# A change to a kernel

A Trainium2 kernel in raw Bass. Each change is traced through the code before it is run; then its result is given, and at the end why.

## The inputs

From the reference program:

~~~python
kernel_name = 'mk_hybrid_d1_jaxref_r8_5ee010'
~~~

The reference program's inputs, by name, type and shape:

~~~text
L0_attn_a_tokens: float32 [8, 256, 128]
L0_attn_a_Wq: float32 [128, 256]
L0_attn_a_Wkv: float32 [128, 1280]
L0_attn_a_Wout: float32 [1024, 128]
L0_attn_b_W: float32 [32, 128]
L0_attn_b_b: float32 [32]
L0_ffn_gate_w: float32 [32, 128]
L0_ffn_expert_gate: float32 [32, 64, 128]
L0_ffn_expert_up: float32 [32, 64, 128]
L0_ffn_expert_down: float32 [32, 128, 64]
L0_ffn_shared_gate_w: float32 [64, 128]
L0_ffn_shared_up_w: float32 [64, 128]
L0_ffn_shared_down_w: float32 [128, 64]
~~~

## The kernel

This version passes the check below. Parts that the changes do not touch are left out, as marked.

~~~python
from contextlib import ExitStack
import numpy as np
import concourse.bass as bass
from concourse import mybir
F32 = mybir.dt.float32
F32R = mybir.dt.float32r
I32 = mybir.dt.int32
ALU = mybir.AluOpType
ACT = mybir.ActivationFunctionType
AX = mybir.AxisListType
P = 128
B, L, D = 8, 256, 128
T = B * L
NT = T // P
# ... lines 15 to 17 left out
NG = H // HG
NS = B * NG
E, I, TOPK, NGRP, TOPG = 32, 64, 8, 8, 4
EPG = E // NGRP
K = 32
CT = 4
CH = CT * P
NC = T // CH
NU = 2 * NC
NE = E // 2
NP = NE + 1
LAG = 4
RING = 5
# ... lines 31 to 48 left out
W2, W0, W1 = 5, 6, 7
G0, D0, MB = 1, 5, 0
# ... lines 51 to 56 left out
class Turns:
    def __init__(self):
        self.at = {}
        self.count = {MB: 0, W2: 0, W0: 0, W1: 0}
    def add(self, bank, *job):
        self.count[bank] += 1
        self.at[job] = (bank, self.count[bank])
def attention_turns(turns):
# ... lines 65 to 80 left out
    for k, job in enumerate(order):
        turns.add((W0, W1, W2)[k % 3], *job)
# ... lines 83 to 85 left out
    for k, job in enumerate(order):
        turns.add((W0, W1)[k % 2], *job)
def expert_turns(turns):
    for u in range(NU + 1):
        if u + 1 < NU:
            turns.add(MB, "px", u + 1)
            turns.add(MB, "pl", u + 1)
        if u:
            turns.add(MB, "fo", u - 1)
        if 2 <= u < NC + 2:
            turns.add(W1, "mx", u - 2)
            turns.add(W1, "ml", u - 2)
# ... lines 98 to 103 stand in the diff
    at, last = {}, {}
    for u in range(NU):
        for p in range(NE):
            bank = (UB[p % 2] if u == 0 else UB[((u - 1) * NE + p) % 3])
            at[u, p] = bank, last.get(bank)
            last[bank] = u * NP + p
    return at
def after(engine, semaphore, count):
    if count <= 0:
        return
    engine.wait_ge(semaphore, count)
def hybrid_layer(nc, x_in, wa_in, wo_in, wb_in, bb_in, gw_in, wf_in, sd_in, band, wdram, out):
    turns = Turns()
    attention_turns(turns)
    expert_turns(turns)
    up_bank = up_banks()
    with ExitStack() as ctx:
        def sb(name, shape, dt=F32):
            return ctx.enter_context(nc.sbuf_tensor(name, shape, dt))
        X = sb("X", [P, NT * D])
        ident = sb("ident", [P, P])
# ... lines 125 to 131 left out
        wout = sb("wout", [P, H * DV // P, D])
# ... lines 133 to 146 left out
        x32 = sb("x32", [P, CH])
        fxh0 = sb("fxh0", [P, CH], F32R)
        fxl0 = sb("fxl0", [P, CH], F32R)
# ... lines 150 to 163 left out
        wTs = sb("wTs", [E, CH])
        PS = ctx.enter_context(nc.psum_tensor("PS", [P, 8, 512], F32))
        Z = Sems(ctx, nc, "full0 full5 full6 full7 free0 free5 free6 free7")
        ld = Sems(ctx, nc, "in_x0 in_x in_wv0 in_wv1 in_wq in_wp in_wo in_wf0 in_wf1 in_sd in_gw in_wb in_bb zeroed")
        cs = Sems(ctx, nc, "id0 id half rid ind0 ind rm rf sel fpad zero sel1 sdz wah wal wfh wfl sdh sdl")
# ... lines 169 to 175 stand in the diff
            bank, k = turns.at[job]
            return Z(f"full{bank}"), k
        def freed(*job):
            bank, k = turns.at[job]
            return Z(f"free{bank}"), k
        def bank_of(*job):
            return turns.at[job][0]
        def free_of(*job):
            return Z(f"free{turns.at[job][0]}")
# ... lines 185 to 222 left out
        with ExitStack() as rest:
            def rb(name, shape, dt=F32):
                return rest.enter_context(nc.sbuf_tensor(name, shape, dt))
            wbc0 = rb("wbc0", [P, NE, CH])
            sil = rb("sil", [P, 2, CH])
            hb = rb("hb", [P, RING, CH])
            hh = rb("hh", [P, RING, CH], F32R)
            hl = rb("hl", [P, RING, CH], F32R)
            hhs = rb("hhs", [P, CH], F32R)
            oT = rb("oT", [P, CH])
            fxh1 = rb("fxh1", [P, CH], F32R)
            fxl1 = rb("fxl1", [P, CH], F32R)
            xm32 = rb("xm32", [P, CH])
            xnm = rb("xnm", [P, 2, CT, P])
            wbc1 = rb("wbc1", [P, NE, CH])
# ... lines 238 to 256 left out
        out_tiles = out.rearrange("(t p) d -> p t d", p=P)
        band_taps = band.rearrange("t (p q) -> p t q", q=BW + 1)
        band_rows = band[:, 0:P * BW].rearrange("t (p q) -> p t q", q=BW)
        def Xt(tile, n=1):
            return X[:, tile * D:(tile + n) * D]
        def pair(u, p):
# ... lines 263 to 268 stand in the diff
            sp.dma_start(X[:, 0:2 * D].rearrange("p (t d) -> p t d", d=D), x_tiles[:, 0:2, :]).then_inc(ld("in_x0"), 16)
            for name, cols in FIRST_WEIGHTS:
                sp.dma_start(wa[:, cols], wa_in[:, cols]).then_inc(ld(name), 16)
            sp.dma_start(X[:, 2 * D:NT * D].rearrange("p (t d) -> p t d", d=D), x_tiles[:, 2:NT, :]).then_inc(ld("in_x"), 16)
            sp.dma_start(wout[:, :, :], wo_in.rearrange("(k p) d -> p k d", p=P)).then_inc(ld("in_wo"), 16)
            sp.dma_start(gw[:, :], gw_in).then_inc(ld("in_gw"), 16)
            sp.dma_start(wb[:, :], wb_in).then_inc(ld("in_wb"), 16)
            sp.dma_start(bb[:, :], bb_in.partition_broadcast(P)).then_inc(ld("in_bb"), 16)
            for m in range(2):
                sp.dma_start(sdr[m * I:(m + 1) * I, :], sd_in).then_inc(ld("in_sd"), 16)
            def weight_piece(k):
                after(sp, cs("wfl"), k - 1)
                sp.dma_start(wfs[:, k % 2, :], wf_in[:, k * PC:(k + 1) * PC]).then_inc(ld(f"in_wf{k % 2}"), 16)
            weight_piece(0)
            weight_piece(1)
            sp.wait_ge(cs("zero"), 1)
            for t in range(NT):
                sp.dma_start(band_rows[:, t, :], zero[:, :]).then_inc(ld("zeroed"), 16)
            for k in range(2, PIECES):
                weight_piece(k)
            def spread_weights(u):
                sp.wait_ge(*freed("pc", u))
                for k in range(len(PARTS) - 1):
                    after(sp, F(f"bc{k}"), 32 * (u - 1))
                sp.dma_start(wdram[u % 2, :, :], wTs[:, :]).then_inc(F("wput"), 16)
                sp.wait_ge(F("wput"), 16 * (u + 1))
                after(sp, F("h"), pair(u - 1, 0))
                if u == 0:
                    sp.wait_ge(*full("g", B - 1, NQ - 1))
                    sp.wait_ge(A("n2v"), 2 * B)
                if u == 1:
                    sp.wait_ge(*freed("y", B - 1, 1))
                rows = wdram[u % 2, :, :].rearrange("(s m) t -> m s t", m=2)
                for k in range(len(PARTS) - 1):
                    a, b = PARTS[k], PARTS[k + 1]
                    if u == 0 and b == NE:
                        sp.wait_ge(cs("wfl"), PIECES)
                    for m in range(2):
                        sp.dma_start(wbc[u % 2][m * I:(m + 1) * I, a:b, :],
                                     rows[m, a:b, :].partition_broadcast(I)).then_inc(F(f"bc{k}"), 16)
            def store(c):
                sp.wait_ge(*freed("fo", NC + c))
                sp.dma_start(out_tiles[:, c * CT:(c + 1) * CT, :],
                             Xt(c * CT, CT).rearrange("p (t d) -> p t d", d=D)).then_inc(fin_out, 16)
            spread_weights(0)
            for u in range(NU):
                if u > NC:
# ... lines 316 to 323 stand in the diff
            g.memset(ident[:, :], 0.0).then_inc(cs("id0"), 1)
            g.memset(half[:, 0:1], 0.5).then_inc(cs("half"), 1)
            g.memset(half[:, 1:2], -0.5).then_inc(cs("half"), 1)
            g.iota(rowid[:, :], pattern=[[0, 1]], base=0, channel_multiplier=1).then_inc(cs("rid"), 1)
            pool.wait_ge(cs("id0"), 1)
            g.affine_select(out=ident[:, :], in_=ident[:, :], compare_op=ALU.not_equal, fill=1.0, base=0,
                            pattern=[[-1, P]], channel_multiplier=1).then_inc(cs("id"), 1)
            pool.wait_ge(cs("half"), 2)
            def inverse_deviation(r):
                pool.wait_ge(A("mv"), 2 * (r + 1))
                after(pool, A("xn"), 2 * r)
                g.tensor_scalar(veA[:, :], mvA[:, :, 1], LN_EPS, None, ALU.add).then_inc(A("ve"), 1)
# ... lines 336 to 355 left out
            def output_norms(q):
                pool.wait_ge(*freed("nt", q))
# ... lines 358 to 362 left out
            def last_output_norms(it):
                q = B - 1
                pool.wait_ge(*freed("nt", q))
                signal = A("sr") if it else A("sr_half")
                g.tensor_tensor(sr[:, it, :], n2o[:, it, :], half[:, 0:1].to_broadcast([P, H]), ALU.pow).then_inc(signal, 1)
# ... lines 368 to 373 left out
            def prep_deviation(u):
                pool.wait_ge(F("p_mv"), CT * (u + 1))
                after(pool, F("p_xn"), CT * u)
                g.tensor_scalar(ve[:, :], mv[:, :, 1], LN_EPS, None, ALU.add).then_inc(F("p_ve"), 1)
# ... lines 378 to 383 left out
            def prep_low(u):
                pool.wait_ge(*freed("px", u))
                g.tensor_tensor(fxl[u % 2][:, :], x32[:, :], fxh[u % 2][:, :].bitcast(F32), ALU.subtract).then_inc(F("p_xl"), 1)
# ... lines 387 to 410 left out
            def mix_deviation(c):
                pool.wait_ge(M("m_mv"), CT * (c + 1))
                after(pool, M("m_xn"), CT * c)
                g.tensor_scalar(mve[:, :], mmv[:, :, 1], LN_EPS, None, ALU.add).then_inc(M("m_ve"), 1)
# ... lines 415 to 419 left out
                g.tensor_tensor(mshift[:, :], mnmean[:, :], mrstd[:, :], ALU.mult).then_inc(M("m_sh"), 1)
            def hidden_low(u, p):
                n = pair(u, p)
                pool.wait_ge(F("hh"), n + 1)
                after(pool, F("dn"), n - RING + 1)
# ... lines 425 to 431 stand in the diff
                    if u == 0 and p == 2:
                        last_output_norms(0)
                    if u == 0 and p == 5:
                        last_output_norms(1)
                    if u == 0 and p == 6:
                        last_output_scales()
                    if p == (3 if u else 4) and u + 1 < NU:
                        prep_low(u + 1)
                    if p == 12 and 1 <= u <= NC:
                        mix_deviation(u - 1)
                    if p == 14 and u + 2 < NU:
                        prep_deviation(u + 2)
        @block.scalar
        def _(act):
            s = nc.scalar
            def first_weights_high(k):
                name, cols = FIRST_WEIGHTS[k]
                act.wait_ge(ld(name), 16)
                s.activation(wah[:, cols], wa[:, cols], ACT.Copy).then_inc(cs("wah"), 1)
            first_weights_high(0)
            first_weights_high(1)
            def tokens_high(n):
                act.wait_ge(*full("xT", n))
                if n:
                    act.wait_ge(*full("g", n - 1, NQ - 1))
                s.activation(xTh[:, :], PS[:, bank_of("xT", n), 0:L], ACT.Copy).then_inc(A("xTh"), 1)
            def keep_values(n, t, k):
                act.wait_ge(*full("v", n, t, k))
                after(act, A("av"), NG * (n - 1))
                s.activation(v[:, n % 2, t, k * 512:(k + 1) * 512], PS[:, bank_of("v", n, t, k), :],
                             ACT.Copy).then_inc(free_of("v", n, t, k), 1)
            def square_values(n, t):
                act.wait_ge(*freed("v", n, t, 0))
                act.wait_ge(*freed("v", n, t, 1))
                after(act, A("n2v"), 2 * n + t)
                s.activation(sqv[:, :], v[:, n % 2, t, :], ACT.Square).then_inc(A("sqv"), 1)
            def square_pairs(n, t):
                act.wait_ge(*full("qk", n, t))
                after(act, A("n2q"), 2 * (n - 1) + t + 1)
                s.activation(sqqk[:, t, :], PS[:, bank_of("qk", n, t), :], ACT.Square).then_inc(free_of("qk", n, t), 1)
            def keep_group(n, j):
                act.wait_ge(*full("g", n, j))
                after(act, A("S"), 2 * (NG * (n - 1) + (2 if j == 0 else NG)))
                s.activation(qk[:, j, :], PS[:, bank_of("g", n, j), :], ACT.Copy).then_inc(free_of("g", n, j), 1)
# ... lines 476 to 482 left out
            def keep_output(i):
                b, g = divmod(i, NG)
                act.wait_ge(A("av"), i + 1)
                if b >= 2:
                    act.wait_ge(*freed("F", b - 2, g))
                s.activation(Osb[:, b % 2, g, :], PS[:, O0, :], ACT.Copy).then_inc(A("Oc"), 1)
                if b >= 1:
                    act.wait_ge(*full("nb", b - 1))
                s.activation(sqO[:, g, :], PS[:, O0, :], ACT.Square).then_inc(A("sqO"), 1)
            def keep_norms(q):
                act.wait_ge(*full("nb", q))
                if q:
                    act.wait_ge(*full("nt", q - 1))
                s.activation(n2T[:, :], PS[:, bank_of("nb", q), 0:L], ACT.Copy).then_inc(free_of("nb", q), 1)
            def keep_factors(q):
                act.wait_ge(*full("ft", q))
                if q:
                    act.wait_ge(*full("F", q - 1, NG - 1))
                s.activation(FT[:, :], PS[:, bank_of("ft", q), 0:L], ACT.Copy).then_inc(free_of("ft", q), 1)
# ... lines 502 to 504 left out
            def weight_high(k):
                act.wait_ge(ld(f"in_wf{k % 2}"), 16 * (k // 2 + 1))
                s.activation(wfh[:, k * PC:(k + 1) * PC], wfs[:, k % 2, :], ACT.Copy).then_inc(cs("wfh"), 1)
            def prep_normalise(u, tiles=range(CT)):
                act.wait_ge(F("p_sh"), u + 1)
                if u:
                    act.wait_ge(*full("px", u - 1))
# ... lines 512 to 514 left out
            def prep_tokens(u):
                act.wait_ge(*full("px", u))
                after(act, F("p_xl"), u)
                if u:
                    act.wait_ge(*full("pl", u - 1))
                s.activation(x32[:, :], PS[:, bank_of("px", u), :], ACT.Copy).then_inc(F("p_x32"), 1)
                s.activation(fxh[u % 2][:, :], PS[:, bank_of("px", u), :], ACT.Copy).then_inc(free_of("px", u), 1)
            def prep_scores(u):
                act.wait_ge(*full("pl", u))
                s.activation(th0[:, :], PS[:, bank_of("pl", u), 0:CT * E], ACT.Tanh, scale=0.5).then_inc(free_of("pl", u), 1)
                act.wait_ge(*freed("pl", u))
                after(act, F("p_ms"), u)
                s.activation(sc[:, :], th0[:, :], ACT.Copy, bias=0.5, scale=0.5).then_inc(F("p_sc"), 1)
            def prep_weights(u):
                act.wait_ge(*full("pc", u))
                after(act, F("wput"), 16 * u)
                s.activation(wTs[:, :], PS[0:E, bank_of("pc", u), :], ACT.Copy).then_inc(free_of("pc", u), 1)
# ... lines 532 to 536 left out
            square_values(0, 0)
# ... lines 538 to 541 left out
            square_values(0, 1)
# ... lines 543 to 548 left out
            for b in range(B):
# ... lines 550 to 556 left out
                if more:
                    keep_values(n, 0, 0)
                    keep_values(n, 0, 1)
                if b:
                    keep_norms(q)
# ... lines 562 to 570 stand in the diff
                weight_high(NG * b + 1)
                if b == B - 2:
                    prep_tokens(0)
                if last:
                    prep_weights(0)
# ... lines 576 to 592 left out
                if b == 0:
                    act.wait_ge(ld("in_sd"), 32)
                    s.activation(wfh[:, WSD:WSD + P], sdr[:, :], ACT.Copy).then_inc(cs("sdh"), 1)
# ... lines 596 to 599 left out
            def gate(u, p):
                n = pair(u, p)
                act.wait_ge(F("G"), n + 1)
                rows = P if p < NE else I
                after(act, F("h"), n - 1)
                s.activation(sil[0:rows, n % 2, :], PS[0:rows, G0 + n % 2, :], ACT.Silu).then_inc(F("silu"), 1)
            def hidden_high(u, p):
                n = pair(u, p)
                act.wait_ge(F("h"), n + 1)
                if p < NE:
                    after(act, F("dn"), n - RING + 1)
                    s.activation(hh[:, n % RING, :], hb[:, n % RING, :], ACT.Copy).then_inc(F("hh"), 1)
                else:
                    after(act, F("dn"), pair(u - 1, NE) + 1)
                    s.activation(hhs[0:I, :], hb[0:I, n % RING, :], ACT.Copy).then_inc(F("hh"), 1)
            def keep_sum(u):
                act.wait_ge(F("dn"), pair(u, NE) + 1)
                if u:
                    act.wait_ge(*full("fo", u - 1))
                s.activation(oT[:, :], PS[:, D0, :], ACT.Copy).then_inc(F("oT"), 1)
            def mix_normalise(c, tiles):
                act.wait_ge(M("m_sh"), c + 1)
                if c >= 2:
                    act.wait_ge(*full("mo", c - 2))
                for t in tiles:
                    s.activation(xnm[:, c % 2, t, :], Xt(c * CT + t), ACT.Identity, bias=mshift[:, t:t + 1],
                                 scale=mrstd[:, t:t + 1]).then_inc(M("m_xn"), 1)
            def mix_put(c):
                act.wait_ge(M("m_w"), c + 1)
                act.wait_ge(ld("zeroed"), 16 * NT)
                for t in range(CT):
                    s.dma_start(band_taps[:, c * CT + t:c * CT + t + 1, 0:K], wS[:, c % 2, t:t + 1, :]).then_inc(M("m_put"), 16)
            def mix_get(c):
                act.wait_ge(M("m_put"), 16 * CT * (c + 1))
                if c:
                    act.wait_ge(*full("mu", c - 1))
                s.dma_start(band4[:, :, :], band_rows[:, c * CT:(c + 1) * CT, :]).then_inc(M("m_get"), 16)
            def mix_tokens(c):
                act.wait_ge(*full("mx", c))
                if c:
                    act.wait_ge(*full("ml", c - 1))
                s.activation(xm32[:, :], PS[:, bank_of("mx", c), :], ACT.Copy).then_inc(free_of("mx", c), 1)
# ... lines 642 to 645 left out
            def mix_band(c):
                act.wait_ge(*full("mb", c))
                if c:
                    act.wait_ge(*full("mo", c - 1))
                s.activation(bs1[:, :, :], PS[:, bank_of("mb", c), :].rearrange("p (t l) -> p t l", t=CT),
                             ACT.Copy).then_inc(free_of("mb", c), 1)
            for u in range(NU):
                first = u == 0
                for p in range(NP):
                    if p == LAG - 1 and u:
                        keep_sum(u - 1)
# ... lines 657 to 659 left out
                    elif u:
                        hidden_high(u - 1, NE)
                    if first:
                        if p == 0:
                            keep_norms(B - 1)
                        if p == 2:
# ... lines 666 to 672 stand in the diff
                    if u + 1 < NU:
                        if p in (0, 1) and not first:
                            prep_normalise(u + 1, range(p * CT // 2, (p + 1) * CT // 2))
                        if p == (3 if first else 2):
                            prep_tokens(u + 1)
                        if p == (5 if first else 4):
                            prep_scores(u + 1)
                        if p == (15 if first else 13):
                            prep_weights(u + 1)
                    if 2 <= u < NC + 2:
                        if p == 3:
# ... lines 684 to 697 stand in the diff
            dve.wait_ge(cs("rid"), 1)
            v_.tensor_scalar(rowm[:, :], rowid[:, :], HG - 1, None, ALU.bitwise_and).then_inc(cs("rm"), 1)
            dve.wait_ge(cs("rm"), 1)
            v_.tensor_copy(rowf[:, :], rowm[:, :]).then_inc(cs("rf"), 1)
            dve.wait_ge(cs("rf"), 1)
# ... lines 703 to 705 left out
            def token_stats(r):
                if r == 1:
                    dve.wait_ge(ld("in_x"), 16)
                for t in range(2):
                    v_.bn_stats(stA[:, t, :], Xt(2 * r + t)).then_inc(A("stats"), 1)
# ... lines 711 to 714 left out
            def normalise(r):
                dve.wait_ge(A("rstd"), r + 1)
                if r:
                    dve.wait_ge(*full("xT", r - 1))
                for t in range(2):
                    v_.tensor_scalar(xnA[:, t, :], Xt(2 * r + t), mvA[:, t, 0:1], rsA[:, t:t + 1],
                                     ALU.subtract, ALU.mult).then_inc(A("xn"), 1)
            def tokens_low(n):
                dve.wait_ge(A("xTh"), n + 1)
                v_.tensor_tensor(xTl[:, :], PS[:, bank_of("xT", n), 0:L], xTh[:, :].bitcast(F32),
                                 ALU.subtract).then_inc(free_of("xT", n), 1)
            def value_norms(n, t):
                dve.wait_ge(A("sqv"), 2 * n + t + 1)
                v_.tensor_reduce(n2[:, n % 3, t, 2 * H:3 * H], sqv[:, :].rearrange("p (h d) -> p h d", d=DV),
                                 AX.X, ALU.add).then_inc(A("n2v"), 1)
            def pair_norms(n, t):
                dve.wait_ge(*freed("qk", n, t))
                v_.tensor_reduce(n2[:, n % 3, t, 0:2 * H], sqqk[:, t, :].rearrange("p (h d) -> p h d", d=DK),
                                 AX.X, ALU.add).then_inc(A("n2q"), 1)
# ... lines 734 to 739 left out
            def squares(i):
                if i >= NS:
                    return
                for f in range(2):
                    dve.wait_ge(A("relu"), 2 * i + f + 1)
                    after(dve, A("av"), i - 1)
                    v_.scalar_tensor_tensor(aT[:, i % 2, 2 * f:2 * f + 2, :], PS[:, S0 + 2 * f:S0 + 2 * f + 2, :], 0.0,
                                            rl[:, f, :, :], ALU.max, ALU.mult).then_inc(A("a"), 1)
            def gather_norms(q):
                dve.wait_ge(*full("nt", q))
# ... lines 750 to 753 left out
            def output_factors(q):
# ... lines 755 to 764 left out
                if q:
                    dve.wait_ge(*full("ft", q - 1))
# ... lines 767 to 771 left out
                v_.tensor_tensor(low, by_group, high, ALU.subtract).then_inc(A("f"), 1)
            def scale_output(q, g):
                dve.wait_ge(*full("F", q, g))
                if q:
                    dve.wait_ge(*full("y", q - 1, 1))
                dve.wait_ge(A("Oc"), NG * q + g + 1)
                v_.tensor_tensor(OTs[:, g, :], Osb[:, q % 2, g, :], PS[:, bank_of("F", q, g), :],
                                 ALU.mult).then_inc(free_of("F", q, g), 1)
            def add_attention(q, it):
                dve.wait_ge(*full("y", q, it))
                v_.tensor_tensor(Xt(2 * q + it), Xt(2 * q + it), PS[:, bank_of("y", q, it), 0:P], ALU.add).then_inc(
                    free_of("y", q, it), 1)
            def weight_low(k):
                dve.wait_ge(cs("wfh"), k + 1)
                v_.tensor_tensor(wfl[:, k * PC:(k + 1) * PC], wfs[:, k % 2, :], wfh[:, k * PC:(k + 1) * PC].bitcast(F32),
                                 ALU.subtract).then_inc(cs("wfl"), 1)
            def prep_stats(u):
                if u < NC:
                    dve.wait_ge(*freed("y", 2 * u + 1, 1))
                else:
                    dve.wait_ge(*freed("mo", u - NC))
                for t in range(CT):
                    v_.bn_stats(stats[:, t, :], Xt((u % NC) * CT + t)).then_inc(F("p_stats"), 1)
# ... lines 795 to 798 left out
            def group_scores(u):
                dve.wait_ge(F("p_sc"), u + 1)
                v_.tensor_reduce(gs[:, :, 0:NGRP], sc[:, :].rearrange("p (t g e) -> p t g e", t=CT, e=EPG), AX.X,
                                 ALU.add).then_inc(F("p_gs"), 1)
# ... lines 803 to 822 left out
            def choose_experts(u):
# ... lines 824 to 826 left out
                v_.tensor_reduce(ws[:, :], m8[:, :, :], AX.X, ALU.add).then_inc(F("p_ws"), 1)
            def combine(u):
                dve.wait_ge(F("p_mr"), CT * (u + 1))
                v_.tensor_tensor(wsel[:, :, :], ms[:, :, :], mr[:, :, :], ALU.subtract).then_inc(F("p_wsel"), 1)
                dve.wait_ge(F("p_ws"), u + 1)
                v_.reciprocal(winv[:, :], ws[:, :]).then_inc(F("p_winv"), 1)
                dve.wait_ge(F("p_winv"), u + 1)
                dve.wait_ge(F("p_wsel"), u + 1)
                if u:
                    dve.wait_ge(*full("pc", u - 1))
                v_.scalar_tensor_tensor(comb[:, :, :], winv[:, :].unsqueeze(2).to_broadcast([P, CT, E]), 1e12, wsel[:, :, :],
                                        ALU.min, ALU.mult).then_inc(F("p_comb"), 1)
# ... lines 839 to 846 left out
            def first_weights_low(k):
                cols = FIRST_WEIGHTS[k][1]
                dve.wait_ge(cs("wah"), k + 1)
                v_.tensor_tensor(wal[:, cols], wa[:, cols], wah[:, cols].bitcast(F32), ALU.subtract).then_inc(cs("wal"), 1)
# ... lines 851 to 882 left out
            squares(0)
# ... lines 884 to 887 left out
            for b in range(B):
# ... lines 889 to 897 left out
                squares(NG * b + 1)
# ... lines 899 to 912 left out
                squares(NG * b + 2)
                if more:
                    value_norms(n, 0)
                    clear_norms(n, 0)
                if b == B - 4:
                    prep_stats(0)
                if more:
# ... lines 920 to 928 stand in the diff
                squares(NG * b + 4)
                if n + 1 < B:
                    tokens_low(n + 1)
                if b == 0:
                    dve.wait_ge(cs("sdh"), 1)
                    v_.tensor_tensor(wfl[0:I, WSD:WSD + P], sdr[0:I, :], wfh[0:I, WSD:WSD + P].bitcast(F32),
                                     ALU.subtract).then_inc(cs("sdl"), 1)
                if r >= 0:
                    add_attention(r, 1)
# ... lines 938 to 941 left out
            def hidden(u, p):
                n = pair(u, p)
                dve.wait_ge(F("silu"), n + 1)
                if p < NE:
                    bank = up_bank[u, p][0]
                    dve.wait_ge(F("U"), u * NE + p + 1)
                    v_.tensor_tensor(PS[:, bank, :], sil[:, n % 2, :], PS[:, bank, :], ALU.mult).then_inc(F("t"), 1)
                    dve.wait_ge(F("t"), u * NE + p + 1)
                    part = next(k for k in range(len(PARTS) - 1) if p < PARTS[k + 1])
                    dve.wait_ge(F(f"bc{part}"), 32 * (u + 1))
                    after(dve, *low_of(n - RING))
                    v_.tensor_tensor(hb[:, n % RING, :], PS[:, bank, :], wbc[u % 2][:, p, :], ALU.mult).then_inc(F("h"), 1)
                else:
                    after(dve, *low_of(n - RING))
                    v_.tensor_tensor(hb[0:I, n % RING, :], sil[0:I, n % 2, :], PS[I:P, G0 + n % 2, :],
                                     ALU.mult).then_inc(F("h"), 1)
            def shared_low(u):
                dve.wait_ge(F("hh"), pair(u, NE) + 1)
                v_.tensor_tensor(hhs[I:P, :], hb[0:I, pair(u, NE) % RING, :], hhs[0:I, :].bitcast(F32),
                                 ALU.subtract).then_inc(F("hls"), 1)
            def add_experts(u):
                c = u % NC
                dve.wait_ge(*full("fo", u))
                v_.tensor_tensor(Xt(c * CT, CT), Xt(c * CT, CT), PS[:, bank_of("fo", u), :], ALU.add).then_inc(
                    free_of("fo", u), 1)
            def mix_stats(c):
                dve.wait_ge(*freed("fo", c))
                for t in range(CT):
                    v_.bn_stats(mstats[:, t, :], Xt(c * CT + t)).then_inc(M("m_stats"), 1)
# ... lines 971 to 974 left out
            def mix_logits(c):
                dve.wait_ge(*full("ml", c))
                v_.tensor_tensor(lb[:, :, :], PS[:, bank_of("ml", c), 0:CT * K].rearrange("p (t k) -> p t k", t=CT),
                                 bb[:, :].unsqueeze(1).to_broadcast([P, CT, K]), ALU.add).then_inc(free_of("ml", c), 1)
                dve.wait_ge(*freed("ml", c))
# ... lines 980 to 982 left out
                v_.tensor_tensor(ls[:, :, :], lb[:, :, :], mx[:, :].unsqueeze(2).to_broadcast([P, CT, K]),
                                 ALU.subtract).then_inc(M("m_ls"), 1)
            def mix_weights(c):
                dve.wait_ge(M("m_e"), c + 1)
                v_.tensor_reduce(es[:, :], ee[:, :, :], AX.X, ALU.add).then_inc(M("m_es"), 1)
# ... lines 988 to 993 left out
            def mix_halo(c):
                dve.wait_ge(*full("mu", c))
                if c:
                    dve.wait_ge(*full("mo", c - 1))
                v_.tensor_copy(bs2[:, :, :], PS[0:K, bank_of("mu", c), 0:CT // 2 * P].rearrange("p (t l) -> p t l", l=P)).then_inc(
                    free_of("mu", c), 1)
            def add_mix(c):
                dve.wait_ge(*full("mo", c))
                v_.tensor_tensor(Xt(c * CT, CT), Xt(c * CT, CT), PS[:, bank_of("mo", c), :], ALU.add).then_inc(
                    free_of("mo", c), 1)
            scale_output(B - 2, 2)
            scale_output(B - 2, 3)
            for u in range(NU):
                first = u == 0
                for p in range(NP):
                    hidden(u, p)
                    if p == 0 and u:
                        shared_low(u - 1)
                    if first:
                        if p == 0:
                            prep_stats(1)
                        if p == 2:
# ... lines 1016 to 1037 stand in the diff
                    if u + 1 < NU:
                        if p == (6 if first else 5):
                            group_scores(u + 1)
                        if p == 7:
                            choose_groups(u + 1)
                        if p == (9 if first else 8):
                            mask_scores(u + 1)
                        if p == (10 if first else 9):
                            choose_experts(u + 1)
                        if p == (12 if first else 10):
                            combine(u + 1)
                    if p == 6 and u:
                        add_experts(u - 1)
                    if p == 12 and 1 <= u <= NC:
# ... lines 1052 to 1059 stand in the diff
                return nc.tensor.matmul(o, w, m, start=start, stop=stop)
            def split3(o, wh_, wl_, mh_, ml_, start=True, stop=True):
                mm(o, wh_, mh_, start, False)
                mm(o, wh_, ml_, False, False)
                return mm(o, wl_, mh_, False, stop)
            filled = {MB: 0, W2: 0, W0: 0, W1: 0}
            def turn(*job):
                bank, k = turns.at[job]
                filled[bank] += 1
                assert filled[bank] == k, (job, bank, k, filled[bank])
                after(pe, Z(f"free{bank}"), k - 1)
                return bank, Z(f"full{bank}")
            def transpose_tokens(n):
                pe.wait_ge(A("xn"), 2 * (n + 1))
                bank, done = turn("xT", n)
                for t in range(2):
                    last = nc.tensor.transpose(PS[:, bank, t * P:(t + 1) * P], xnA[:, t, :], ident[:, :])
                last.then_inc(done, 1)
# ... lines 1078 to 1080 left out
            def values(n, t, k):
                bank, done = turn("v", n, t, k)
                by_token(n, t, W_V + 512 * k, bank).then_inc(done, 1)
            def pairs(n, t):
                bank, done = turn("qk", n, t)
                by_token(n, t, W_QK, bank).then_inc(done, 1)
            def group(n, j):
                bank, done = turn("g", n, j)
# ... lines 1089 to 1092 left out
                last.then_inc(done, 1)
            def score(i):
# ... lines 1095 to 1098 left out
                pe.wait_ge(*freed("g", b, jq))
                pe.wait_ge(*freed("g", b, 1))
# ... lines 1101 to 1121 left out
            def norms(q):
                pe.wait_ge(A("sqO"), NG * (q + 1))
                bank, done = turn("nb", q)
# ... lines 1125 to 1128 left out
                last.then_inc(done, 1)
            def transpose_norms(q):
                pe.wait_ge(*freed("nb", q))
                bank, done = turn("nt", q)
                for it in range(2):
                    last = nc.tensor.transpose(PS[:, bank, it * P:(it + 1) * P], n2T[:, it * P:(it + 1) * P], ident[:, :])
                last.then_inc(done, 1)
            def transpose_factors(q):
                pe.wait_ge(A("f"), q + 1)
                bank, done = turn("ft", q)
                for it in range(2):
                    last = nc.tensor.transpose(PS[:, bank, it * P:(it + 1) * P], Fpad[:, it, :], ident[:, :])
                last.then_inc(done, 1)
            def spread_factors(q, pair_of_groups):
                pe.wait_ge(*freed("ft", q))
                groups = (2 * pair_of_groups, 2 * pair_of_groups + 1)
                turns_of = [turn("F", q, g) for g in groups]
                for s in range(2):
                    for g, (bank, done) in zip(groups, turns_of):
                        rows = slice(SLOT * g, SLOT * (g + 1))
                        last = mm(PS[:, bank, s * L:(s + 1) * L], sel[rows, s, :], FT[rows, :], True, True)
                        if s == 1:
                            last.then_inc(done, 1)
            def project(q, it):
                for g in range(NG):
                    pe.wait_ge(*freed("F", q, g))
                bank, done = turn("y", q, it)
                nk = H * DV // P
                for k in range(nk):
                    last = mm(PS[:, bank, 0:P], OTs[:, k // 2, (k % 2) * L + it * P:(k % 2) * L + (it + 1) * P], wout[:, k, :],
                              k == 0, k == nk - 1)
                last.then_inc(done, 1)
            def prep_transpose(u):
                pe.wait_ge(F("p_xn"), CT * (u + 1))
                bank, done = turn("px", u)
                for t in range(CT):
                    last = nc.tensor.transpose(PS[:, bank, t * P:(t + 1) * P], xnp[:, t, :], ident[:, :])
                last.then_inc(done, 1)
            def prep_logits(u):
                pe.wait_ge(F("p_x32"), u + 1)
                bank, done = turn("pl", u)
                for t in range(CT):
                    last = mm(PS[:, bank, t * E:(t + 1) * E], x32[:, t * P:(t + 1) * P], gw[:, :], True, True)
                last.then_inc(done, 1)
            def prep_combine(u):
                pe.wait_ge(F("p_comb"), u + 1)
                bank, done = turn("pc", u)
                for t in range(CT):
                    last = nc.tensor.transpose(PS[0:E, bank, t * P:(t + 1) * P], comb[:, t, :], ident[:, :])
                last.then_inc(done, 1)
            pe.wait_ge(cs("id"), 1)
            transpose_tokens(0)
            pe.wait_ge(*freed("xT", 0))
# ... lines 1182 to 1199 left out
            for b in range(B):
# ... lines 1201 to 1205 left out
                if more:
                    pe.wait_ge(*freed("xT", n))
# ... lines 1208 to 1248 left out
            def gate_up(u, p):
# ... lines 1250 to 1254 left out
                if p == NE:
                    cols = slice(WS0, WS0 + P)
                    split3(PS[:, G0 + n % 2, :], wfh[:, cols], wfl[:, cols], xh_, xl_).then_inc(F("G"), 1)
                    return
                cols = slice(WG0 + p * P, WG0 + (p + 1) * P)
                split3(PS[:, G0 + n % 2, :], wfh[:, cols], wfl[:, cols], xh_, xl_).then_inc(F("G"), 1)
# ... lines 1261 to 1265 left out
                if bank == W0 and used is None:
                    pe.wait_ge(Z(f"free{W0}"), turns.count[W0])
                cols = slice(WU0 + p * P, WU0 + (p + 1) * P)
                split3(PS[:, bank, :], wfh[:, cols], wfl[:, cols], xh_, xl_).then_inc(F("U"), 1)
            def down(u, p):
                n = pair(u, p)
                pe.wait_ge(*low_of(n))
                if p == 0:
                    after(pe, F("oT"), u)
                    if u == 0:
                        pe.wait_ge(Z(f"free{W2}"), turns.count[W2])
                if p < NE:
                    cols = slice(WD0 + p * P, WD0 + (p + 1) * P)
                    split3(PS[:, D0, :], wfh[:, cols], wfl[:, cols], hh[:, n % RING, :], hl[:, n % RING, :],
                           start=p == 0, stop=False).then_inc(F("dn"), 1)
                else:
                    cols = slice(WSD, WSD + P)
                    mm(PS[:, D0, :], wfh[:, cols], hhs[:, :], False, False)
                    mm(PS[:, D0, :], wfl[:, cols], hhs[:, :], False, True).then_inc(F("dn"), 1)
            def transpose_sum(u):
                pe.wait_ge(F("oT"), u + 1)
                bank, done = turn("fo", u)
                for t in range(CT):
                    last = nc.tensor.transpose(PS[:, bank, t * P:(t + 1) * P], oT[:, t * P:(t + 1) * P], ident[:, :])
                last.then_inc(done, 1)
            def mix_transpose(c):
                pe.wait_ge(M("m_xn"), CT * (c + 1))
                bank, done = turn("mx", c)
                for t in range(CT):
                    last = nc.tensor.transpose(PS[:, bank, t * P:(t + 1) * P], xnm[:, c % 2, t, :], ident[:, :])
                last.then_inc(done, 1)
            def mix_logits(c):
                pe.wait_ge(*freed("mx", c))
                bank, done = turn("ml", c)
                for t in range(CT):
                    last = mm(PS[:, bank, t * K:(t + 1) * K], xm32[:, t * P:(t + 1) * P], wb[:, :], True, True)
                last.then_inc(done, 1)
            def mix_bands(c):
                pe.wait_ge(M("m_get"), 16 * (c + 1))
                bank, done = turn("mb", c)
                for t in range(CT):
                    last = nc.tensor.transpose(PS[:, bank, t * P:(t + 1) * P], band4[:, t, 0:P], ident[:, :])
                last.then_inc(done, 1)
            def mix_halo(c):
                bank, done = turn("mu", c)
                for j in range(CT // 2):
                    last = nc.tensor.transpose(PS[0:K, bank, j * P:(j + 1) * P], band4[:, 2 * j, P:BW], ident[:, :])
                last.then_inc(done, 1)
            def mix_apply(c):
                pe.wait_ge(*freed("mb", c))
                pe.wait_ge(*freed("mu", c))
                bank, done = turn("mo", c)
# ... lines 1318 to 1322 left out
                last.then_inc(done, 1)
# ... lines 1324 to 1328 left out
            for u in range(NU):
                pe.wait_ge(F("p_xl"), u + 1)
                first = u == 0
                for p in range(NP):
                    n = pair(u, p)
                    if n >= LAG and p != LAG:
                        down(*divmod(n - LAG, NP))
# ... lines 1336 to 1338 left out
                    if first:
                        if p == 0:
                            spread_factors(B - 2, 1)
                            norms(B - 1)
                        if p == 1:
                            project(B - 2, 0)
                        if p == 2:
# ... lines 1346 to 1359 stand in the diff
                        if p == (3 if first else 2):
                            prep_transpose(u + 1)
                        if p == (5 if first else 4):
                            prep_logits(u + 1)
                        if p == (14 if first else 12):
                            prep_combine(u + 1)
                    if p == 6 and u:
                        transpose_sum(u - 1)
# ... lines 1368 to 1381 stand in the diff
           L0_ffn_shared_down_w):
    def c(a):
        return np.ascontiguousarray(a)
    wq = np.asarray(L0_attn_a_Wq)
    wkv = np.asarray(L0_attn_a_Wkv).reshape(D, H, DK + DV)
    wk, wv = wkv[:, :, :DK], wkv[:, :, DK:]
    slots = np.zeros((2 * NQ, D, HG, 2, DK), np.float32)
    for g in range(NG):
        heads = slice(HG * g, HG * (g + 1))
        slots[WQ_G[g], :, :, g % 2] = wq.reshape(D, H, DK)[:, heads]
        slots[WK_G[g // 2], :, :, g % 2] = wk[:, heads]
    wa = np.concatenate([slots.transpose(1, 0, 2, 3, 4).reshape(D, 2 * NQ * P), wq, wk.reshape(D, H * DK), wv.reshape(D, H * DV)], axis=1)
    eg = np.asarray(L0_ffn_expert_gate).transpose(2, 0, 1).reshape(D, E * I)
    eu = np.asarray(L0_ffn_expert_up).transpose(2, 0, 1).reshape(D, E * I)
    ed = np.asarray(L0_ffn_expert_down).reshape(NE, 2, D, I).transpose(1, 3, 0, 2).reshape(2 * I, NE * D)
    sg = np.asarray(L0_ffn_shared_gate_w).T
    su = np.asarray(L0_ffn_shared_up_w).T
    return {
        "x": c(np.asarray(L0_attn_a_tokens).reshape(T, D)),
# ... lines 1401 to 1408 left out
def kernel(**inputs):
# ... lines 1410 to 1415 left out
    band = nc.dram_tensor("band_dram", (NT, P * (BW + 1)), F32, kind="Internal").ap()
    wdram = nc.dram_tensor("w_dram", (2, E, CH), F32, kind="Internal").ap()
    out = nc.dram_tensor("out_dram", (T, D), F32, kind="ExternalOutput").ap()
    hybrid_layer(nc, *args, band, wdram, out)
    r = run_bass_kernel_spmd(nc, [{f"{n}_dram": arrays[n] for n in INPUTS}], core_ids=[0])
    return r.results[0]["out_dram"].reshape(B, L, D)
~~~

## The check

Each version is built for the chip and then run in the instruction-level simulator with its race detector on. The run must end, and the outputs must be finite and agree with the reference within bounds. A version can fail by a data race, a semaphore race, a deadlock, NaN or inf, wrong values, a read of memory that it has not written, or a refusal by the build. The simulator fills memory that was never written with NaN and refuses most reads of bytes that still belong to an earlier tile.

## Change 1, to the kernel above

~~~diff
--- before.py
+++ after.py
@@ -98,6 +98,8 @@
             turns.add(W1, "mb", u - 2)
             turns.add(MB, "mu", u - 2)
             turns.add(W1, "mo", u - 2)
+        if u == NU:
+            turns.add(W1, "fo_b", NU - 1)
         if u + 1 < NU:
             turns.add(MB, "pc", u + 1)
 def up_banks():
@@ -169,7 +171,7 @@
         A = Sems(ctx, nc, "stats mv ve rstd xn xTh vraw sqv n2v n2q nm nm_v rr vi vc0 vc vp S relu a av Oc sqO "
                           "sr sr_half n th nmx rec f1 ff fhi f")
         F = Sems(ctx, nc, "p_stats p_mv p_ve p_nm p_rstd p_sh p_xn p_x32 p_xl p_th p_sc p_gs p_g8 p_gr p_gm p_gsel p_ms p_m8 p_mr "
-                          "p_ws p_wsel p_winv p_comb wput bc0 bc1 bc2 bc3 bc4 bc5 G U silu t h hh hl hls dn oT")
+                          "p_ws p_wsel p_winv p_comb wput bc0 bc1 bc2 bc3 bc4 bc5 G U silu t h hh hl hl_last hls dn oT oT_b")
         M = Sems(ctx, nc, "m_stats m_mv m_ve m_nm m_rstd m_sh m_xn m_mx m_ls m_e m_es m_er m_w m_put m_get m_bs2")
         fin_out = ctx.enter_context(nc.semaphore("out_written"))
         def full(*job):
@@ -263,6 +265,8 @@
             return u * NP + p
         def low_of(n):
             u, p = divmod(n, NP)
+            if n == NU * NP - 2:
+                return F("hl_last"), 1
             return (F("hl"), u * NE + p + 1) if p < NE else (F("hls"), u + 1)
         @block.sync
         def _(sp):
@@ -316,8 +320,10 @@
                     store(u - NC - 1)
                 if u + 1 < NU:
                     spread_weights(u + 1)
-            store(NC - 1)
-            sp.wait_ge(fin_out, 16 * NC)
+            sp.wait_ge(*freed("fo", NU - 1))
+            sp.dma_start(out_tiles[:, NT - CT:NT - CT // 2, :],
+                         Xt(NT - CT, CT // 2).rearrange("p (t d) -> p t d", d=D)).then_inc(fin_out, 16)
+            sp.wait_ge(fin_out, 16 * (NC + 1))
         @block.gpsimd
         def _(pool):
             g = nc.gpsimd
@@ -425,7 +431,7 @@
                 g.tensor_tensor(hl[:, n % RING, :], hb[:, n % RING, :], hh[:, n % RING, :].bitcast(F32),
                                 ALU.subtract).then_inc(F("hl"), 1)
             for u in range(NU):
-                for p in range(NE):
+                for p in range(NE if u < NU - 1 else NE - 1):
                     hidden_low(u, p)
                     if u == 0 and p == 0:
                         prep_deviation(1)
@@ -562,9 +568,9 @@
                 weight_high(NG * b)
                 relu(NG * b + 2)
                 if more:
-                    square_values(n, 0)
                     keep_values(n, 1, 0)
                     keep_values(n, 1, 1)
+                    square_values(n, 0)
                 keep_output(NG * b + 1)
                 if more:
                     square_values(n, 1)
@@ -666,7 +672,7 @@
                             prep_normalise(1)
                         if p == 8:
                             tanh_norms(B - 1)
-                        if p == 10:
+                        if p == 11:
                             keep_factors(B - 1)
                     if 2 <= u < NC + 2 and p == 0:
                         mix_tokens(u - 2)
@@ -684,14 +690,20 @@
                             mix_exp(u - 2)
                         if p == 5:
                             mix_put(u - 2)
-                        if p == 8:
+                        if p == 7:
                             mix_get(u - 2)
-                        if p == 12:
+                        if p == 11:
                             mix_band(u - 2)
                     if 1 <= u <= NC and p in (15, 16):
                         mix_normalise(u - 1, range((p - 15) * CT // 2, (p - 14) * CT // 2))
             hidden_high(NU - 1, NE)
-            keep_sum(NU - 1)
+            act.wait_ge(F("dn"), NU * NP)
+            act.wait_ge(*full("fo", NU - 2))
+            s.activation(oT[:, 0:CH // 2], PS[:, D0, 0:CH // 2], ACT.Copy).then_inc(F("oT"), 1)
+            s.activation(oT[:, CH // 2:CH], PS[:, D0, CH // 2:CH], ACT.Copy).then_inc(F("oT_b"), 1)
+            act.wait_ge(*freed("fo_b", NU - 1))
+            s.dma_start(out_tiles[:, NT - CT // 2:NT, :],
+                        Xt(NT - CT // 2, CT // 2).rearrange("p (t d) -> p t d", d=D)).then_inc(fin_out, 16)
         @block.vector
         def _(dve):
             v_ = nc.vector
@@ -920,9 +932,9 @@
                     value_norms(n, 1)
                     clear_norms(n, 1)
                 weight_low(NG * b + 1)
-                squares(NG * b + 3)
                 if r >= 0:
                     add_attention(r, 0)
+                squares(NG * b + 3)
                 if b:
                     output_factors(q)
                 weight_low(NG * b + 2)
@@ -1016,22 +1028,23 @@
                             gather_norms(B - 1)
                         if p == 8:
                             output_factors(B - 1)
-                        if p == 11:
+                        if p == 12:
                             scale_output(B - 1, 0)
                             scale_output(B - 1, 1)
-                        if p == 13:
+                        if p == 14:
                             scale_output(B - 1, 2)
                             scale_output(B - 1, 3)
                         if p in (1, 3):
                             add_attention(B - 2, p // 2)
-                        if p in (15, 16):
-                            add_attention(B - 1, p - 15)
+                        if p == 16:
+                            add_attention(B - 1, 0)
+                            add_attention(B - 1, 1)
                     if 2 <= u < NC + 2:
                         if p == 2:
                             mix_logits(u - 2)
                         if p == 4:
                             mix_weights(u - 2)
-                        if p == 11:
+                        if p == 10:
                             mix_halo(u - 2)
                         if p == 13:
                             add_mix(u - 2)
@@ -1052,8 +1065,19 @@
                         mix_stats(u - 1)
                     if p == 14 and u + 2 < NU:
                         prep_stats(u + 2)
+            n = pair(NU - 1, NE - 1)
+            dve.wait_ge(F("hh"), n + 1)
+            dve.wait_ge(F("dn"), n - RING + 1)
+            v_.tensor_tensor(hl[:, n % RING, :], hb[:, n % RING, :], hh[:, n % RING, :].bitcast(F32),
+                             ALU.subtract).then_inc(F("hl_last"), 1)
             shared_low(NU - 1)
-            add_experts(NU - 1)
+            h = CT // 2
+            dve.wait_ge(*full("fo", NU - 1))
+            v_.tensor_tensor(Xt(NT - CT, h), Xt(NT - CT, h), PS[:, bank_of("fo", NU - 1), 0:h * P], ALU.add).then_inc(
+                free_of("fo", NU - 1), 1)
+            dve.wait_ge(*full("fo_b", NU - 1))
+            v_.tensor_tensor(Xt(NT - h, h), Xt(NT - h, h), PS[:, bank_of("fo_b", NU - 1), 0:h * P], ALU.add).then_inc(
+                free_of("fo_b", NU - 1), 1)
         @block.tensor
         def _(pe):
             def mm(o, w, m, start, stop):
@@ -1346,14 +1370,15 @@
                             transpose_norms(B - 1)
                         if p == 3:
                             project(B - 2, 1)
-                        if p == 10:
+                        if p == 11:
                             transpose_factors(B - 1)
-                        if p == 11:
+                        if p == 12:
                             spread_factors(B - 1, 0)
-                        if p == 13:
+                        if p == 14:
                             spread_factors(B - 1, 1)
-                        if p in (15, 16):
-                            project(B - 1, p - 15)
+                        if p == 16:
+                            project(B - 1, 0)
+                            project(B - 1, 1)
                     if 2 <= u < NC + 2 and p == 0:
                         mix_transpose(u - 2)
                     if u + 1 < NU:
@@ -1368,14 +1393,20 @@
                     if 2 <= u < NC + 2:
                         if p == 2:
                             mix_logits(u - 2)
-                        if p == 11:
+                        if p == 10:
                             mix_bands(u - 2)
                             mix_halo(u - 2)
                         if p == 13:
                             mix_apply(u - 2)
             for n in range(NU * NP - LAG, NU * NP):
                 down(*divmod(n, NP))
-            transpose_sum(NU - 1)
+            for job, ready, count, first in (("fo", F("oT"), NU, 0), ("fo_b", F("oT_b"), 1, CT // 2)):
+                pe.wait_ge(ready, count)
+                bank, done = turn(job, NU - 1)
+                for t in range(CT // 2):
+                    last = nc.tensor.transpose(PS[:, bank, t * P:(t + 1) * P], oT[:, (first + t) * P:(first + t + 1) * P],
+                                               ident[:, :])
+                last.then_inc(done, 1)
 INPUTS = ["x", "wa", "wo", "wb", "bb", "gw", "wf", "sd"]
 def layout(L0_attn_a_tokens, L0_attn_a_Wq, L0_attn_a_Wkv, L0_attn_a_Wout, L0_attn_b_W, L0_attn_b_b, L0_ffn_gate_w,
            L0_ffn_expert_gate, L0_ffn_expert_up, L0_ffn_expert_down, L0_ffn_shared_gate_w, L0_ffn_shared_up_w,
~~~

### Trace

1. Hunks in diff order.
- `expert_turns` gains job `fo_b` on W1 (bank 7) at `u == NU`.
- `F` gains semaphores `hl_last` and `oT_b`.
- `low_of` special-cases `n == NU * NP - 2`.
- SP stores only the first half of the last chunk and waits `fin_out` for `16 * (NC + 1)`.
- Pool drops `hidden_low` for the last u at p = 15.
- ACT moves `square_values(n, 0)` behind two `keep_values`.
- ACT moves `keep_factors(B - 1)` from p 10 to 11, `mix_get` from 8 to 7 and `mix_band` from 12 to 11.
- ACT's tail splits `oT` in two and issues one output DMA.
- DVE swaps `squares(NG * b + 3)` with `add_attention(r, 0)`.
- DVE moves last-batch `scale_output` and `add_attention` later, and `mix_halo` from 11 to 10.
- DVE's tail computes the last `hl` and adds the experts in two halves.
- PE moves the last-batch factor, spread and project work later, `mix_bands`/`mix_halo` from 11 to 10, and splits the last transpose.

2. Constants: NT = 16, CT = 4, CH = 512, NC = 4, NU = 8, NE = 16, NP = 17, so NU*NP = 136. The special n is 134 = `pair(7, 15)`.

3. Turn table. The loop runs u = 0..8. At u = 8 it adds `fo` 7 on MB, skips the mix jobs, and adds `fo_b` 7 on W1. The last W1 job before it is `mo` 3, added at u = 5. PE calls `turn("fo", 7)` and then `turn("fo_b", 7)`, so the `filled[bank] == k` assertion holds for both banks. `turn` waits free7 at k-1, which `add_mix(3)` raises at u = 5. No printed wait uses `turns.count[W1]`; the whole-count waits name W0 and W2. The new job's key matches in the three engine blocks that use it.

4. Does `low_of` change meaning for anyone else? Its printed users are `down(n)` and `hidden` with `n - RING`. The largest `n - RING` is 130, so only `down(134)` sees `hl_last`. Pool now raises `hl` 7*16 + 15 = 127 times. `down(133)`, p = 14, waits `hl` at 112 + 15 = 127, so it is met exactly. `down(135)` waits `hls` at 8, from `shared_low(7)`. The dropped Pool trip p = 15 carries no other job, since the last Pool condition is p = 14. The counts agree.

5. DVE's replacement. It waits `hh` >= 135 and `dn` >= 134 - 5 + 1 = 130. `hb[:, 4, :]` was written by DVE's own `hidden(7, 15)`. ACT's `hidden_high(7, 15)` waits `h` >= 135 before it raises `hh`, so DVE's same-engine read-after-write is closed through a completion semaphore, as the Trainium skill asks on its VectorE page. The old slot-4 data (n = 129) was read by `down(129)`, whose completion gives `dn` = 130; Pool's older write of the slot preceded that read. Both the WAR and the WAW are ordered.

6. Can that wait cycle? In PE's main loop the last `down` is n = 131, so `dn` 130 comes without `hl_last`. ACT's `hidden_high(7, 15)` needs `dn` 130 and `h` 135, both already on the way. DVE then runs `shared_low(7)`, which needs `hh` 136 from `hidden_high(7, 16)`; that needs `h` 136, produced before DVE's tail. Then `down(134)` and `down(135)` proceed. No edge returns. The operands are SBUF with equal start partitions and an F32R output, as `shared_low` and `weight_low` write on DVE.

7. ACT's tail. `dn` >= 136 is `pair(7, 16) + 1`, and `full("fo", 6)` protects the old `oT`; both are `keep_sum`'s waits. `oT` counts: `keep_sum` 0..6 gives 7 and the first half gives 8. PE waits `oT` at NU = 8 and then `oT_b` at 1. The halves are disjoint columns 0:256 and 256:512, and the second job reads tiles 2 and 3 of `oT`. While PE writes bank 0, ACT reads bank 5 (D0). While DVE reads bank 0, PE writes bank 7. The PSUM page forbids two engines in one bank and quadrant together; these are always different banks.

8. DVE's tail adds X tiles 12:14 from bank 0 columns 0:256, after `full("fo", 7)`, and tiles 14:16 from bank 7, after `full("fo_b", 7)`. SP waits `freed("fo", 7)` and stores tiles 12 and 13. ACT waits `freed("fo_b", 7)` and stores 14 and 15. Each DMA follows the completed write of exactly the bytes it reads.

9. Is `fin_out` ambiguous with two queues raising it? Stores 0, 1, 2 come at u = 5, 6, 7; two halves make five, 5*16 = 80 = `16 * (NC + 1)`. The single wait is for the total, so partial arrivals cannot satisfy it.

10. The last batch at u = 0. PE p = 11 transposes factors after `f` = 8 from DVE p = 8. ACT p = 11 copies to `FT`. PE p = 12 spreads groups 0 and 1; DVE p = 12 scales them. PE p = 14 spreads 2 and 3, on banks freed by DVE p = 12; DVE p = 14 scales them. PE p = 16 projects twice; DVE p = 16 adds twice. Each consumer sits at the same or a later p than its producer, and DVE reaches p = 14 before PE needs it at 16. The job order per bank is unchanged, so the assertion holds. A DVE wait at p = 16 follows `hidden(0, 16)`, whose gate work is not behind anything DVE p = 16 produces.

11. Do later readers outrun the delayed residual? `prep_stats(3)` runs at u = 1, p = 14 and waits `freed("y", 7, 1)`. `spread_weights(1)` waits the same before writing `wbc1`. Bank 6 in the up rotation waits the full W0 count, which DVE's u = 0, p = 16 completes before u = 1. `keep_sum(0)` writes `oT` only after `dn` 17, and that `down` is behind both projects on PE, whose matmuls complete in program order. `xnm` and `xm32` are written later still. Exact overlays are in left-out lines; the last `project(B - 1, 1)` stays at p = 16 as before, and `FT` is read no later than p = 14.

12. Mix moves. ACT p = 5 puts, p = 7 waits `m_put` at 64*(c+1) and gets; PE p = 10 waits `m_get` and fills `mb` and `mu`; DVE p = 10 empties `mu`; ACT p = 11 empties `mb`; PE p = 13 applies. MB order stays `fo` (p 6), `mu` (10), `pc` (12). `bs2` and `bs1` still wait for `mo` c-1, and `band4` for `mu` c-1. All closed.

13. Attention moves. `square_values(n, 0)` keeps its waits on `freed("v", n, 0, ·)` and `n2v`. The new edge is that `value_norms(n, 0)` on DVE follows `keep_values(n, 1, ·)` on ACT. A cycle would need PE's `v(n, 1)` to depend on DVE work after `value_norms(n, 0)`. DVE work after `value_norms(n, 1)` already depended on those copies through `square_values(n, 1)`, leaving only `clear_norms(n, 0)` and one `prep_stats(0)` in the gap. No printed wait of `values` reaches these.

14. The `squares`/`add_attention` swap makes `a` for 4b+3 wait on `full("y", r, 0)`. A deadlock needs PE to issue `project(r, 0)` behind work that depends on `squares(4b + 3)`. PE's batch body, lines 1208 to 1248, is left out, so this stays unproven; `add_attention(r, 1)` coming after `squares(4b + 4)` suggests that `project(r, 0)` lies earlier. Buffers do not overlap.

15. Weighing: no printed line shows a fault. The riskiest new access is PE's read of DVE's `hl[:, 4, :]`, closed by `return F("hl_last"), 1` in `low_of`. The remaining doubt is a deadlock from the swap in step 14. The forecast is a pass.

Verdict before the run: it passes the check (chance of passing: 84 in 100).

### Result

The version passed the check. It also gave the right result on a Trainium2 chip.

## Why change 1 passed

A near version failed with a data race:

~~~text
PsumBankConflict: PSUM bank conflict (core 0): DVE READ(PS) and the earlier Activation READ(PS) both use PSUM bank 5, partitions 0-31, and nothing orders them: the earlier instruction is Activation instruction #685 and engine DVE is only synchronized with Activation instructions through #684.
Prior Instruction I-2885 : ACT Activation wait:S[full0]>=32 out=[dt.float32@oT_set:[[512, 128], [1, 256]]] in=[dt.float32@PS_set+2560:[[4096, 128], [1, 256]], 0, 1, 0] func=ActivationFunctionType.Copy  update:S[oT]++1
Current Instruction I-5154 : DVE TensorCopy wait:S[full0]>=32 out=[dt.float32@oT_set+256:[[512, 128], [1, 256]]] in=[dt.float32@PS_set+2816:[[4096, 128], [1, 256]]]  update:S[oT_b]++1
~~~

From that version to this one (the hunks that bear on the fault; 2 others are left out):

~~~diff
--- before.py
+++ after.py
@@ -99,4 +99,6 @@
             turns.add(MB, "mu", u - 2)
             turns.add(W1, "mo", u - 2)
+        if u == NU:
+            turns.add(W1, "fo_b", NU - 1)
         if u + 1 < NU:
             turns.add(MB, "pc", u + 1)
@@ -699,5 +701,6 @@
             act.wait_ge(*full("fo", NU - 2))
             s.activation(oT[:, 0:CH // 2], PS[:, D0, 0:CH // 2], ACT.Copy).then_inc(F("oT"), 1)
-            act.wait_ge(*freed("fo", NU - 1))
+            s.activation(oT[:, CH // 2:CH], PS[:, D0, CH // 2:CH], ACT.Copy).then_inc(F("oT_b"), 1)
+            act.wait_ge(*freed("fo_b", NU - 1))
             s.dma_start(out_tiles[:, NT - CT // 2:NT, :],
                         Xt(NT - CT // 2, CT // 2).rearrange("p (t d) -> p t d", d=D)).then_inc(fin_out, 16)
@@ -1069,14 +1072,11 @@
                              ALU.subtract).then_inc(F("hl_last"), 1)
             shared_low(NU - 1)
-            dve.wait_ge(F("dn"), NU * NP)
-            dve.wait_ge(*full("fo", NU - 2))
-            v_.tensor_copy(oT[:, CH // 2:CH], PS[:, D0, CH // 2:CH]).then_inc(F("oT_b"), 1)
             h = CT // 2
-            bank = bank_of("fo", NU - 1)
-            dve.wait_ge(F("fo_a"), 1)
-            v_.tensor_tensor(Xt(NT - CT, h), Xt(NT - CT, h), PS[:, bank, 0:h * P], ALU.add).then_inc(F("sum_a"), 1)
             dve.wait_ge(*full("fo", NU - 1))
-            v_.tensor_tensor(Xt(NT - h, h), Xt(NT - h, h), PS[:, bank, h * P:CT * P], ALU.add).then_inc(
+            v_.tensor_tensor(Xt(NT - CT, h), Xt(NT - CT, h), PS[:, bank_of("fo", NU - 1), 0:h * P], ALU.add).then_inc(
                 free_of("fo", NU - 1), 1)
+            dve.wait_ge(*full("fo_b", NU - 1))
+            v_.tensor_tensor(Xt(NT - h, h), Xt(NT - h, h), PS[:, bank_of("fo_b", NU - 1), 0:h * P], ALU.add).then_inc(
+                free_of("fo_b", NU - 1), 1)
         @block.tensor
         def _(pe):
@@ -1401,11 +1401,11 @@
             for n in range(NU * NP - LAG, NU * NP):
                 down(*divmod(n, NP))
-            bank, done = turn("fo", NU - 1)
-            for ready, count, tiles, signal in ((F("oT"), NU, range(CT // 2), F("fo_a")),
-                                                (F("oT_b"), 1, range(CT // 2, CT), done)):
+            for job, ready, count, first in (("fo", F("oT"), NU, 0), ("fo_b", F("oT_b"), 1, CT // 2)):
                 pe.wait_ge(ready, count)
-                for t in tiles:
-                    last = nc.tensor.transpose(PS[:, bank, t * P:(t + 1) * P], oT[:, t * P:(t + 1) * P], ident[:, :])
-                last.then_inc(signal, 1)
+                bank, done = turn(job, NU - 1)
+                for t in range(CT // 2):
+                    last = nc.tensor.transpose(PS[:, bank, t * P:(t + 1) * P], oT[:, (first + t) * P:(first + t + 1) * P],
+                                               ident[:, :])
+                last.then_inc(done, 1)
 INPUTS = ["x", "wa", "wo", "wb", "bb", "gw", "wf", "sd"]
 def layout(L0_attn_a_tokens, L0_attn_a_Wq, L0_attn_a_Wkv, L0_attn_a_Wout, L0_attn_b_W, L0_attn_b_b, L0_ffn_gate_w,
~~~

The easiest place to break was the split tail. The PSUM page forbids two engines in one bank and quadrant at once, reads against reads and disjoint columns included. That rule decides the case, and the message enforces it.

The near version let ACT copy `PS[:, D0, 0:CH // 2]` while DVE ran `v_.tensor_copy(oT[:, CH // 2:CH], PS[:, D0, CH // 2:CH])`. Both waited for `full0` at 32, and neither waited for the other. The message names exactly that pair, two reads of bank 5.

Here ACT makes both copies: `s.activation(oT[:, CH // 2:CH], PS[:, D0, CH // 2:CH], ACT.Copy)` follows the first on one engine, so no second engine reads bank 5 there.

A second conflict was likely in the near version (not run past the first). After `fo_a`, DVE read bank 0 columns `0:h * P` while PE transposed the second half into the same bank. `turns.add(W1, "fo_b", NU - 1)` moves that half to bank 7, so DVE reading bank 0 and PE writing bank 7 do not meet.

Each half keeps its own chain: `oT` to `fo`, `oT_b` to `fo_b`, and each store waits for the matching `freed`. The moved last `hl` is tied by `return F("hl_last"), 1`, which `down(134)` waits on.

The trace in hindsight. The forecast was right. Step 7 decided it: ACT alone reads bank 5, and PE and DVE work in banks 0 and 7 by turns. Steps 3 and 8 support it with the turn and the `freed` waits. 

Recounted: 7*16 + 15 = 127 `hl` increments, `dn` 134 - 5 + 1 = 130, and 3 stores plus 2 halves give 80 on `fin_out`.

Step 14 left a possible deadlock from the `squares`/`add_attention` swap, resting on PE's left-out batch body; the completed runs settle it for this version. Step 11 also rested on left-out overlays, and step 10's bank order partly on left-out lines. Step 7 named the rule, but step 15 ranked the `hl_last` read as the riskiest access; the near version's message points at the bank split instead.

To carry over. When a PSUM evacuation is split in halves to overlap engines, check that no two engines touch one bank and quadrant unordered, even for two reads of disjoint columns. Keep both copies on one engine, or give each half its own bank.
